# A change to a kernel

A Trainium2 kernel in raw Bass. Each change is traced through the code before it is run; then its result is given, and at the end why.

## The inputs

The reference program's inputs, by name, type and shape:

~~~text
x: float32 [16, 128, 1024]
ctx_4096: float32 [16, 128, 1024]
g_xattn: float32 [2]
g_ffn: float32 [2]
L0_ffn_base_W: float32 [1024, 1024]
L0_ffn_base_b: float32 [1024]
L0_ffn_router_W: float32 [15, 1024]
L0_ffn_router_b: float32 [15]
L0_ffn_A: float32 [8, 16, 1024]
L0_ffn_B: float32 [8, 1024, 16]
L0_ffn_expert_map: int32 [15]
L1_ffn_W: float32 [1024, 1024]
L1_ffn_b: float32 [1024]
L1_ffn_A: float32 [8, 1024, 16]
L1_ffn_B: float32 [8, 16, 1024]
L1_ffn_p_scores: float32 [8]
~~~

## The kernel

This version passes the check below. Parts that the changes do not touch are left out, as marked.

~~~python
import numpy as np
import concourse.bass as bass
from concourse import mybir
from contextlib import ExitStack
FP = mybir.dt.float32
FR = mybir.dt.float32r
ALU = mybir.AluOpType
ACT = mybir.ActivationFunctionType
AX = mybir.AxisListType
B, L, D = 16, 128, 1024
P = 128
KT = D // P
HALF = 512
E, R = 8, 16
ER = E * R
NR = 2 * E - 1
AR = ER + NR + 1
TOPK = int(2 * np.log(L))
assert TOPK == 9
LN_EPS, EPS, C_CLAMP, LORA_SCALE = 1e-5, 1e-6, 0.5, 2.0
NEG, NEG_TEST = -3.0e38, -1.0e38
(F_CYC, F_CYC_V, F_NEG, F_NEG_V, I_CORR_A, I_CORR_B, I_CYC_A, I_CYC_B, I_NEG_A, I_NEG_B, LAST_ROW,
# ... lines 23 to 46 left out
    def __init__(self, eng, sem, per):
        self.eng, self.sem, self.per = eng, sem, per
    def begin(self, b):
        self.base, self.n = b * self.per, 0
    def add(self, ins):
        self.n += 1
        ins.then_inc(self.sem, 1)
    def wait(self):
        self.eng.wait_ge(self.sem, self.base + self.n)
    def end(self):
        assert self.n == self.per, (self.n, self.per)
def exact3(nc, out, stat, mov, start, stop):
    nc.tensor.matmul(out, stat[1], mov[0], start=start, stop=False)
    nc.tensor.matmul(out, stat[0], mov[1], start=False, stop=False)
    return nc.tensor.matmul(out, stat[0], mov[0], start=False, stop=stop)
def correlation_and_routed_ffn(nc, x, ctx_in, g_x, g_f, w_t, bias, ar_t, rb, b_t, emap, consts, x2_dram):
    ctx = ExitStack()
    with ctx:
        def sb(name, shape, dt=FP):
            return ctx.enter_context(nc.sbuf_tensor(name, shape, dt))
        def pb(name, cols):
            return ctx.enter_context(nc.psum_tensor(name, [P, cols], FP))
        def sem(name):
            return ctx.enter_context(nc.semaphore(name))
# ... lines 71 to 143 left out
        SPLITS = [(w_t[k], D, wh[:, k, :], wl[:, k, :]) for k in range(KT)]
# ... lines 145 to 147 left out
        def staged(n):
            cols = SPLITS[n][1]
            v = stage[n % 2][:, 0:cols]
            return v if cols == D else v.rearrange("p (k a) -> p k a", a=AR)
        block = ctx.enter_context(nc.Block())
        def whole_loop(eng, first, body, last):
            first()
            with eng.Fori(0, (B - 2) // 2) as p:
                for s in (1, 2):
                    body(p * 2 + s, s % 2, p + (s // 2))
            body(B - 1, (B - 1) % 2, (B - 1) // 2)
            last()
        @block.sync
        def _(sp):
            sp.dma_start(cst[:, :, :], consts).then_inc(consts_in, 16)
            sp.dma_start(gates[:, 0:1], g_x[0:1].partition_broadcast(P)).then_inc(gates_in, 16)
            sp.dma_start(gates[:, 1:2], g_f[0:1].partition_broadcast(P)).then_inc(gates_in, 16)
            for s in range(2):
                sp.dma_start(cs[s][:, :], ctx_in[s]).then_inc(c_in[s], 16)
                sp.dma_start(xs[s][:, :], x[s]).then_inc(x_in[s], 16)
            sp.dma_start(gbias[:, :], bias.partition_broadcast(P)).then_inc(gbias_in, 16)
            sp.dma_start(rbb[:, :], rb.partition_broadcast(P)).then_inc(small_in, 16)
            sp.dma_start(mapi[:, :], emap.partition_broadcast(P)).then_inc(small_in, 16)
            for n in range(2):
                sp.dma_start(staged(n), SPLITS[n][0]).then_inc(stage_in[n], 16)
            def swaps(b):
                for src, dst, made, swap in ((kc, kcs, kc_sb, swap_c), (kn, kns, kn_sb, swap_n)):
                    sp.wait_ge(made, b + 1)
                    sp.dma_start(dst[0:P // 2, :], src[P // 2:P, :]).then_inc(swap, 16)
                    sp.dma_start(dst[P // 2:P, :], src[0:P // 2, :]).then_inc(swap, 16)
            def body(b, s, half):
                swaps(b)
                sp.wait_ge(x2_ready, b)
                sp.dma_start(x2_dram[b - 1], x2[:, :]).then_inc(x2_out, 16)
            def reload(b, s):
                sp.wait_ge(out_mm, b + 1)
                sp.dma_start(cs[s][:, :], ctx_in[b + 2]).then_inc(c_in[s], 16)
                sp.wait_ge(x1_ready, b + 1)
                sp.dma_start(xs[s][:, :], x[b + 2]).then_inc(x_in[s], 16)
            swaps(0)
            for n in range(2, len(SPLITS)):
                sp.wait_ge(stage_hi, n - 1)
                sp.wait_ge(stage_lo, n - 1)
                sp.dma_start(staged(n), SPLITS[n][0]).then_inc(stage_in[n % 2], 16)
            reload(0, 0)
            with sp.Fori(0, (B - 4) // 2) as p:
                for s in (1, 2):
                    body(p * 2 + s, s % 2, None)
                    reload(p * 2 + s, s % 2)
            body(B - 3, 1, None)
            reload(B - 3, 1)
            body(B - 2, 0, None)
            body(B - 1, 1, None)
            sp.wait_ge(x2_ready, B)
            sp.dma_start(x2_dram[B - 1], x2[:, :]).then_inc(x2_out, 16)
            sp.wait_ge(x2_out, 16 * B)
        @block.gpsimd
        def _(pool):
            chl, chf = Chain(pool, pool_l, 1), Chain(pool, pool_f, 1)
            nc.gpsimd.memset(pows[:, :], -0.5).then_inc(pow_ready, 1)
            def rstd(mv, rs, made, ready, ch, b):
                ch.begin(b)
                pool.wait_ge(made, b + 1)
                pool.nop(nofuse=True)
                ch.add(nc.gpsimd.tensor_scalar(rs[:, :], mv[:, 1:2], LN_EPS, None, ALU.add))
                ch.wait()
                nc.gpsimd.tensor_tensor(rs[:, :], rs[:, :], pows[:, :], ALU.pow).then_inc(ready, 1)
                ch.end()
            def l0(b):
                pool.wait_ge(mask_ready, b + 1)
                pool.wait_ge(e_done, b + 1)
                nc.gpsimd.tensor_tensor(wm[:, :], wm[:, :], ew[:, :], ALU.mult).then_inc(w_ready, 1)
            def x1_bias(b, s):
                pool.wait_ge(x1_ready, b + 1)
                pool.wait_ge(gb_ready, 1)
                if not (isinstance(b, int) and b == 0):
                    pool.wait_ge(x2_ready, b)
                nc.gpsimd.tensor_tensor(x1b[:, :], x1[s][:, :], gbias[:, :], ALU.add).then_inc(x1b_ready, 1)
            pool.wait_ge(pow_ready, 1)
            rstd(mv0, rs0, mv0_ready, rs0_ready, chl, 0)
            l0(0)
            rstd(mv0, rs0, mv0_ready, rs0_ready, chl, 1)
            with pool.Fori(0, (B - 2) // 2) as p:
                for s in (1, 2):
                    b = p * 2 + s
                    rstd(mv1, rs1, mv1_ready, rs1_ready, chf, b - 1)
                    x1_bias(b - 1, (s - 1) % 2)
                    l0(b)
                    rstd(mv0, rs0, mv0_ready, rs0_ready, chl, b + 1)
            for b in (B - 1, B):
                rstd(mv1, rs1, mv1_ready, rs1_ready, chf, b - 1)
                x1_bias(b - 1, (b - 1) % 2)
                if b < B:
                    l0(b)
        @block.scalar
        def _(act):
            def setup():
                act.wait_ge(gates_in, 32)
                nc.scalar.activation(tg[:, :], gates[:, :], ACT.Tanh).then_inc(tanh_done, 1)
            def split_weights():
                for n, (_, _, hi, _) in enumerate(SPLITS):
                    act.wait_ge(stage_in[n % 2], 16 * (n // 2 + 1))
                    nc.scalar.activation(hi, staged(n), ACT.Copy).then_inc(stage_hi, 1)
# ... lines 251 to 271 left out
            def wt_out(b):
                act.wait_ge(wt_mm, b + 1)
                nc.scalar.activation(wts[:, :], ps_x[:, :], ACT.Copy).then_inc(wt_sb, 1)
            def yt_out(b):
                act.wait_ge(yt_mm, b + 1)
                if not (isinstance(b, int) and b == 0):
                    act.wait_ge(main_mm, b)
                nc.scalar.activation(yh[:, :, :], ps_x[:, :].rearrange("p (k t) -> p k t", t=P),
                                     ACT.Copy).then_inc(yt_hi, 1)
            def router_exp(b):
                act.wait_ge(lm_ready, b + 1)
                nc.scalar.activation(pe_[:, :], lg[:, :], ACT.Exp, bias=nlm[:, 0:1],
                                     accum_out=psum_[:, 0:1]).then_inc(pexp, 1)
            def ht_out(b):
                act.wait_ge(ht_mm, b + 1)
                if not (isinstance(b, int) and b == 0):
                    act.wait_ge(lora_mm, b)
                nc.scalar.activation(hth[:, :], ps_t[:, 0:P], ACT.Copy).then_inc(ht_hi, 1)
            def first():
                setup()
                k_out(0)
                corr_exp(0)
                wt_out(0)
                split_weights()
            def body(b, s, half):
                k_out(b)
                yt_out(b - 1)
                corr_exp(b)
                wt_out(b)
                router_exp(b - 1)
                ht_out(b - 1)
            def last():
                yt_out(B - 1)
                router_exp(B - 1)
                ht_out(B - 1)
# ... lines 307 to 312 left out
                def step(ins):
                    n[0] += 1
                    ins.then_inc(setup_dve, 1)
# ... lines 316 to 325 left out
            def split_weights():
                for n, (_, _, hi, lo) in enumerate(SPLITS):
                    dve.wait_ge(stage_hi, n + 1)
                    nc.vector.tensor_tensor(lo, staged(n), hi.bitcast(FP), ALU.subtract).then_inc(stage_lo, 1)
            def stats(src, mv, ready, ch):
                for h in range(2):
                    ch.add(nc.vector.bn_stats(bn[:, h, :], src[:, h * HALF:(h + 1) * HALF]))
                ch.wait()
                dve.nop(nofuse=True)
                nc.vector.bn_aggr(mv[:, :], bn[:, :, :]).then_inc(ready, 1)
# ... lines 336 to 353 left out
            def yt_low(b):
                dve.wait_ge(yt_hi, b + 1)
                nc.vector.tensor_tensor(yl[:, :, :], ps_x[:, :].rearrange("p (k t) -> p k t", t=P),
                                        yh[:, :, :].bitcast(FP), ALU.subtract).then_inc(yt_lo, 1)
            def products(b):
                dve.wait_ge(q_mm, b + 1)
                dve.wait_ge(kc_sb, b + 1)
                if not (isinstance(b, int) and b == 0):
                    dve.wait_ge(out_mm, b)
                chl.add(nc.vector.tensor_tensor(pa[:, :], ps_y[:, :], kc[:, :], ALU.mult))
                dve.wait_ge(swap_c, 32 * (b + 1))
                nc.vector.tensor_tensor(pbm[:, :], ps_y[:, :], kcs[:, :], ALU.mult).then_inc(prod_ab, 1)
# ... lines 366 to 450 left out
            def ht_low(b):
                dve.wait_ge(ht_hi, b + 1)
                nc.vector.tensor_tensor(htl[:, :], ps_t[:, 0:P], hth[:, :].bitcast(FP),
                                        ALU.subtract).then_inc(ht_lo, 1)
# ... lines 455 to 462 left out
            def first():
                setup()
                ln_x(0, 0, 0)
                products(0)
                top_lags(0)
                split_weights()
                conv(0, 0)
                ln_x(1, 1, 0)
# ... lines 471 to 483 left out
            def last():
                ln_x1(B - 1, (B - 1) % 2)
                yt_low(B - 1)
                router(B - 1)
                ht_low(B - 1)
                x2_out_step(B - 1)
# ... lines 490 to 498 left out
            def cols(h):
                return slice(h * HALF, (h + 1) * HALF)
            def transform(out, mat, data, done):
                for h in range(2):
                    ins = nc.tensor.matmul(out[:, cols(h)], cst[:, mat, :], data[:, cols(h)], start=True, stop=True)
                ins.then_inc(done, 1)
# ... lines 505 to 515 left out
            def correlate(b):
                pe.wait_ge(prod_ab, b + 1)
                for g in range(KT):
                    blk = slice(g * P, (g + 1) * P)
                    nc.tensor.matmul(ps_y[:, blk], pa[:, blk], cst[:, I_CORR_A, :], start=True, stop=False)
                    ins = nc.tensor.matmul(ps_y[:, blk], pbm[:, blk], cst[:, I_CORR_B, :], start=False, stop=True)
                ins.then_inc(corr_mm, 1)
            def weights_back(b):
                pe.wait_ge(w_ready, b + 1)
                for g in range(KT):
                    blk = slice(g * P, (g + 1) * P)
                    ins = nc.tensor.transpose(ps_x[:, blk], wm[:, blk], cst[:, IDENT, :])
                ins.then_inc(wt_mm, 1)
# ... lines 529 to 541 left out
            def transpose_y(b):
                pe.wait_ge(y_ready, b + 1)
                for g in range(KT):
                    blk = slice(g * P, (g + 1) * P)
                    ins = nc.tensor.transpose(ps_x[:, blk], y[:, blk], cst[:, IDENT, :])
                ins.then_inc(yt_mm, 1)
# ... lines 548 to 559 left out
            def transpose_h(b):
                pe.wait_ge(hw_ready, b + 1)
                nc.tensor.transpose(ps_t[:, 0:P], hw[:, :], cst[:, IDENT, :]).then_inc(ht_mm, 1)
            def lora(b):
                pe.wait_ge(ht_lo, b + 1)
                for h in range(2):
                    ins = exact3(nc, ps_f[:, cols(h)], (hth[:, :], htl[:, :]), (bh[:, cols(h)], bl[:, cols(h)]),
                                 False, True)
                ins.then_inc(lora_mm, 1)
            def first():
                pe.wait_ge(consts_in, 16)
                forward(0, 0, 0)
                pe.wait_ge(kn_sb, 1)
                correlate(0)
                weights_back(0)
                convolve(0, 0)
            def body(b, s, half):
                forward(b, s, half)
                pe.wait_ge(kn_sb, b + 1)
                transpose_y(b - 1)
                correlate(b)
                ffn_main(b - 1)
                weights_back(b)
                transpose_h(b - 1)
                lora(b - 1)
                convolve(b, s)
            def last():
                pe.wait_ge(wn_prod, B)
                transpose_y(B - 1)
                ffn_main(B - 1)
                transpose_h(B - 1)
                lora(B - 1)
            whole_loop(pe, first, body, last)
def attention_and_clamped_ffn(nc, ctx_in, ctx_t, g_x, g_f, w_t, bias, a_t, b_t, pscores, consts, x2_dram, out):
    ctx = ExitStack()
    with ctx:
        def sb(name, shape, dt=FP):
            return ctx.enter_context(nc.sbuf_tensor(name, shape, dt))
        def pb(name, cols):
            return ctx.enter_context(nc.psum_tensor(name, [P, cols], FP))
        def sem(name):
            return ctx.enter_context(nc.semaphore(name))
        TILES = D // P
        GT = 2
        GROUPS = TILES // GT
        GC = GT * P
        ident = sb("ident2", [P, P])
        wh, wl = sb("w1_hi", [P, KT, D], FR), sb("w1_lo", [P, KT, D], FR)
        ah, al = sb("a1_hi", [P, KT, ER], FR), sb("a1_lo", [P, KT, ER], FR)
        bh, bl = sb("b1_hi", [P, D], FR), sb("b1_lo", [P, D], FR)
        zbias = sb("z_bias", [P, D])
        pbc = sb("p_scores_b", [P, E])
        gates, tg = sb("gates2", [P, 2]), sb("tanh_gates2", [P, 2])
        pow_n, pow_p = sb("minus_half", [P, 1]), sb("plus_half", [P, 2])
        x2 = [sb(f"x2in_{s}", [P, D]) for s in range(2)]
        c = sb("ctx_stage", [P, D])
        q = sb("ln_out", [P, D])
        ch = [sb(f"c_hi_{s}", [P, D], FR) for s in range(2)]
        cl = [sb(f"c_lo_{s}", [P, D], FR) for s in range(2)]
        qh = [sb(f"q_hi_{s}", [P, D], FR) for s in range(2)]
        ql = [sb(f"q_lo_{s}", [P, D], FR) for s in range(2)]
        vh, vl = sb("v_t_hi", [P, KT, P], FR), sb("v_t_lo", [P, KT, P], FR)
        pr = [sb(f"probs_{s}", [P, D]) for s in range(2)]
        pth = [sb(f"probs_t_hi_{s}", [P, KT, GC], FR) for s in range(2)]
        ptl = [sb(f"probs_t_lo_{s}", [P, KT, GC], FR) for s in range(2)]
        nmx = sb("neg_row_max", [P, TILES])
        rsum = sb("row_sum", [P, TILES])
        rinv = sb("row_inv", [P, TILES])
        x3 = [sb(f"x3_{s}", [P, D]) for s in range(2)]
        z = sb("z", [P, D])
        yh, yl = sb("y_t_hi", [P, KT, P], FR), sb("y_t_lo", [P, KT, P], FR)
        bn = sb("bn2", [P, 2, 6])
        mv2, mv3 = sb("mean_var_x2", [P, 2]), sb("mean_var_x3", [P, 2])
        rs2, rs3 = sb("rstd_x2", [P, 1]), sb("rstd_x3", [P, 1])
        us = sb("u_scaled", [P, ER])
        uth, utl = sb("u_t_hi", [P, P], FR), sb("u_t_lo", [P, P], FR)
        nrm = sb("square_sums", [P, 4])
        nrt = sb("norm_roots", [P, 2])
        gam = sb("gamma", [P, 1])
        x4 = sb("x4", [P, D])
        ps_s = [pb(f"ps_s{s}", D) for s in range(2)]
        ps_t = [pb(f"ps_t{s}", HALF) for s in range(2)]
        ps_o = pb("ps_o", HALF)
        ps_f = pb("ps_f2", HALF)
        const_in, gates_in, small_in = sem("const2_in"), sem("gates2_in"), sem("small2_in")
        x2_in = [sem("x2_in0"), sem("x2_in1")]
        c_in, ct_in = sem("c2_in"), sem("ct2_in")
        stage_in = [sem("stage2_in0"), sem("stage2_in1")]
        stage_hi, stage_lo = sem("stage2_hi"), sem("stage2_lo")
        tanh_done, pow_ready, out_done = sem("tanh2_done"), sem("pow2_ready"), sem("out_done")
        mv2_r, mv3_r, rs2_r, rs3_r = sem("mv2_r"), sem("mv3_r"), sem("rs2_r"), sem("rs3_r")
        q_r, q_hi, q_lo = sem("q2_r"), sem("q2_hi"), sem("q2_lo")
        c_hi, c_lo, v_hi, v_lo = sem("c2_hi"), sem("c2_lo"), sem("v2_hi"), sem("v2_lo")
        s_mm, t_mm, av_mm = sem("s_mm"), sem("t_mm"), sem("av_mm")
        yt_mm, z_mm, u_mm, ut_mm, m_mm = sem("yt2_mm"), sem("z_mm"), sem("u_mm"), sem("ut_mm"), sem("m_mm")
        max_r, exp_r, inv_r, prob_r = sem("max_r"), sem("exp_r"), sem("inv_r"), sem("prob_r")
        t_hi, t_lo, x3_r = sem("t_hi"), sem("t_lo"), sem("x3_r")
        y_r, yt_hi, yt_lo = sem("y2_r"), sem("yt2_hi"), sem("yt2_lo")
        u_r, ut_hi, ut_lo = sem("u_r"), sem("ut_hi"), sem("ut_lo")
        m_sb, sq_m, z_r, sq_z, root_r, zm_r, x4_r = (sem("m_sb"), sem("sq_m"), sem("z_r"), sem("sq_z"),
                                                     sem("root_r"), sem("z_plus_m"), sem("x4_r"))
        dve_q, dve_y, dve_g = sem("dve_q"), sem("dve_y"), sem("dve_g")
        pool_q, pool_y, pool_n = sem("pool_q"), sem("pool_y"), sem("pool_n")
        stage = [x4, z]
        SPLITS = [(w_t[k], wh[:, k, :], wl[:, k, :]) for k in range(KT)]
        SPLITS += [(b_t, bh[:, :], bl[:, :]), (a_t, ah[:, :, :].rearrange("p k a -> p (k a)"),
                                               al[:, :, :].rearrange("p k a -> p (k a)"))]
        block = ctx.enter_context(nc.Block())
        def fixed(b, below):
            return isinstance(b, int) and b < below
        def cols(h):
            return slice(h * HALF, (h + 1) * HALF)
        def all_batches(eng, batch):
            batch(0, 0, 0, False, False, True)
            batch(1, 1, 1, True, False, True)
            with eng.Fori(0, (B - 4) // 2) as p:
                for s in (0, 1):
                    batch(p * 2 + (s + 2), s, p + (s + 1), True, True, True)
            batch(B - 2, 0, (B - 1) // 2, True, True, True)
            batch(B - 1, 1, B // 2, True, True, False)
        @block.sync
        def _(sp):
            sp.dma_start(x2[0][:, :], x2_dram[0]).then_inc(x2_in[0], 16)
            sp.dma_start(c[:, :], ctx_in[0]).then_inc(c_in, 16)
            sp.dma_start(gates[:, 0:1], g_x[1:2].partition_broadcast(P)).then_inc(gates_in, 16)
            sp.dma_start(gates[:, 1:2], g_f[1:2].partition_broadcast(P)).then_inc(gates_in, 16)
            sp.dma_start(ident[:, :], consts[:, IDENT, :]).then_inc(const_in, 16)
            sp.dma_start(x2[1][:, :], x2_dram[1]).then_inc(x2_in[1], 16)
            for n in range(2):
                sp.dma_start(stage[n][:, :], SPLITS[n][0]).then_inc(stage_in[n], 16)
            sp.dma_start(zbias[:, :], bias.partition_broadcast(P)).then_inc(small_in, 16)
            sp.dma_start(pbc[:, :], pscores.partition_broadcast(P)).then_inc(small_in, 16)
            def load_ctx_t(b):
                sp.wait_ge(c_lo, b + 1)
                sp.dma_start(c[:, :].rearrange("p (k c) -> p k c", c=P), ctx_t[b]).then_inc(ct_in, 16)
            def load_ctx(b):
                sp.wait_ge(v_lo, b)
                sp.dma_start(c[:, :], ctx_in[b]).then_inc(c_in, 16)
            def load_x2(b, s):
                sp.wait_ge(x3_r, GROUPS * (b - 1))
                sp.dma_start(x2[s][:, :], x2_dram[b]).then_inc(x2_in[s], 16)
            def store(b):
                sp.wait_ge(x4_r, b + 1)
                sp.dma_start(out[b], x4[:, :]).then_inc(out_done, 16)
            load_ctx_t(0)
            for n in range(2, len(SPLITS)):
                if n == 6:
                    load_ctx(1)
                    load_ctx_t(1)
                sp.wait_ge(stage_hi, n - 1)
                sp.wait_ge(stage_lo, n - 1)
                sp.dma_start(stage[n % 2][:, :], SPLITS[n][0]).then_inc(stage_in[n % 2], 16)
            def batch(b, s, half_next, ffn, fin, more):
                if fin:
                    store(b - 2)
                if ffn and more:
                    load_x2(b + 1, 1 - s)
                    load_ctx(b + 1)
                    load_ctx_t(b + 1)
            all_batches(sp, batch)
            store(B - 2)
            store(B - 1)
            sp.wait_ge(out_done, 16 * B)
        @block.gpsimd
        def _(pool):
            chq, chy, chn = Chain(pool, pool_q, 2), Chain(pool, pool_y, 1), Chain(pool, pool_n, 1)
            nc.gpsimd.memset(pow_n[:, :], -0.5).then_inc(pow_ready, 1)
            nc.gpsimd.memset(pow_p[:, :], 0.5).then_inc(pow_ready, 1)
            pool.wait_ge(pow_ready, 2)
            def rstd_x2(b):
                chq.begin(b)
                pool.wait_ge(mv2_r, b + 1)
                pool.nop(nofuse=True)
                chq.add(nc.gpsimd.tensor_scalar(rs2[:, :], mv2[:, 1:2], LN_EPS, None, ALU.add))
                chq.wait()
                chq.add(nc.gpsimd.tensor_tensor(rs2[:, :], rs2[:, :], pow_n[:, :], ALU.pow))
                chq.wait()
                pool.nop(nofuse=True)
                nc.gpsimd.tensor_scalar(rs2[:, :], rs2[:, :], float(L) ** -0.5, None, ALU.mult).then_inc(rs2_r, 1)
                chq.end()
            def low_parts(b, s):
                pool.wait_ge(q_hi, b + 1)
                nc.gpsimd.tensor_tensor(ql[s][:, :], q[:, :], qh[s][:, :].bitcast(FP), ALU.subtract).then_inc(q_lo, 1)
                pool.wait_ge(c_hi, b + 1)
                nc.gpsimd.tensor_tensor(cl[s][:, :], c[:, :], ch[s][:, :].bitcast(FP),
                                        ALU.subtract).then_inc(c_lo, 1)
            def v_low(b):
                pool.wait_ge(v_hi, b + 1)
                nc.gpsimd.tensor_tensor(vl[:, :, :], c[:, :].rearrange("p (k c) -> p k c", c=P),
                                        vh[:, :, :].bitcast(FP), ALU.subtract).then_inc(v_lo, 1)
            def normalise(b, n):
                pool.wait_ge(inv_r, TILES * b + n + 1)
                pool.nop(nofuse=True)
                nc.gpsimd.tensor_scalar(pr[n % 2][:, :], pr[n % 2][:, :], rinv[:, n:n + 1], tg[:, 0:1],
                                        ALU.mult, ALU.mult).then_inc(prob_r, 1)
            def rstd_x3(b):
                chy.begin(b)
                pool.wait_ge(mv3_r, b + 1)
                pool.nop(nofuse=True)
                chy.add(nc.gpsimd.tensor_scalar(rs3[:, :], mv3[:, 1:2], LN_EPS, None, ALU.add))
                chy.wait()
                nc.gpsimd.tensor_tensor(rs3[:, :], rs3[:, :], pow_n[:, :], ALU.pow).then_inc(rs3_r, 1)
                chy.end()
            def roots(b):
                chn.begin(b)
                pool.wait_ge(sq_z, 2 * (b + 1))
                pool.wait_ge(sq_m, 2 * (b + 1))
                chn.add(nc.gpsimd.tensor_tensor(nrt[:, :], nrm[:, 0:2], nrm[:, 2:4], ALU.add))
                chn.wait()
                nc.gpsimd.tensor_tensor(nrt[:, :], nrt[:, :], pow_p[:, :], ALU.pow).then_inc(root_r, 1)
                chn.end()
            def batch(b, s, half_next, ffn, fin, more):
                for n in range(TILES - 1):
                    if n == 0 and fin:
                        roots(b - 2)
                    if n == 2:
                        v_low(b)
                        if ffn:
                            rstd_x3(b - 1)
                    if n == 4 and more:
                        rstd_x2(b + 1)
                    normalise(b, n + 1)
                    if n == 4 and more:
                        low_parts(b + 1, 1 - s)
                if more:
                    normalise(b + 1, 0)
            rstd_x2(0)
            low_parts(0, 0)
            pool.wait_ge(tanh_done, 1)
            normalise(0, 0)
            all_batches(pool, batch)
            roots(B - 2)
            rstd_x3(B - 1)
            roots(B - 1)
        @block.scalar
        def _(act):
            def high_parts(b, s):
                act.wait_ge(q_r, b + 1)
                if not fixed(b, 2):
                    act.wait_ge(s_mm, TILES * (b - 1))
                nc.scalar.activation(qh[s][:, :], q[:, :], ACT.Copy).then_inc(q_hi, 1)
                act.wait_ge(c_in, 16 * (b + 1))
                nc.scalar.activation(ch[s][:, :], c[:, :], ACT.Copy).then_inc(c_hi, 1)
            def v_high(b):
                act.wait_ge(ct_in, 16 * (b + 1))
                if not fixed(b, 1):
                    act.wait_ge(av_mm, GROUPS * b)
                nc.scalar.activation(vh[:, :, :], c[:, :].rearrange("p (k c) -> p k c", c=P),
                                     ACT.Copy).then_inc(v_hi, 1)
            def exps(b, n):
                act.wait_ge(max_r, TILES * b + n + 1)
                if not (fixed(b, 1) and n < 2):
                    act.wait_ge(t_mm, 2 * TILES * b + 2 * (n - 1))
                nc.scalar.activation(pr[n % 2][:, :], ps_s[n % 2][:, :], ACT.Exp, bias=nmx[:, n:n + 1],
                                     accum_out=rsum[:, n:n + 1]).then_inc(exp_r, 1)
            def tile_high(b, n):
                g = n // GT
                for h in range(2):
                    act.wait_ge(t_mm, 2 * (TILES * b + n) + h + 1)
                    if n % GT == 0 and not (fixed(b, 1) and g < 2):
                        act.wait_ge(av_mm, GROUPS * b + g - 1)
                    nc.scalar.activation(pth[g % 2][:, 4 * h:4 * h + 4, (n % GT) * P:(n % GT + 1) * P],
                                         ps_t[h][:, :].rearrange("p (k t) -> p k t", t=P),
                                         ACT.Copy).then_inc(t_hi, 1)
            def y_high(b):
                for h in range(2):
                    act.wait_ge(yt_mm, 2 * b + h + 1)
                    if not fixed(b, 1):
                        act.wait_ge(z_mm, 2 * b)
                    nc.scalar.activation(yh[:, 4 * h:4 * h + 4, :],
                                         ps_t[h][:, :].rearrange("p (k t) -> p k t", t=P),
                                         ACT.Copy).then_inc(yt_hi, 1)
            def u_high(b):
                act.wait_ge(ut_mm, b + 1)
                if not fixed(b, 1):
                    act.wait_ge(m_mm, 2 * b)
                nc.scalar.activation(uth[:, :], ps_f[:, 0:P], ACT.Copy).then_inc(ut_hi, 1)
            def m_out(b, h):
                act.wait_ge(m_mm, 2 * b + h + 1)
                if not fixed(b, 1) and h == 0:
                    act.wait_ge(out_done, 16 * b)
                    act.wait_ge(root_r, b)
                nc.scalar.activation(x4[:, cols(h)], ps_f[:, :], ACT.Copy).then_inc(m_sb, 1)
                act.wait_ge(m_sb, 2 * b + h + 1)
                nc.scalar.activation(ps_f[:, :], ps_f[:, :], ACT.Square,
                                     accum_out=nrm[:, 2 * h + 1:2 * h + 2]).then_inc(sq_m, 1)
            def z_squares(b, h):
                act.wait_ge(z_r, 2 * b + h + 1)
                nc.scalar.activation(ps_f[:, :], z[:, cols(h)], ACT.Square,
                                     accum_out=nrm[:, 2 * h:2 * h + 1]).then_inc(sq_z, 1)
            def split(n):
                act.wait_ge(stage_in[n % 2], 16 * (n // 2 + 1))
                nc.scalar.activation(SPLITS[n][1], stage[n % 2][:, :], ACT.Copy).then_inc(stage_hi, 1)
            def batch(b, s, half_next, ffn, fin, more):
                for n in range(TILES):
                    if n == 7 and ffn:
                        z_squares(b - 1, 0)
                    tile_high(b, n)
                    if n < TILES - 2:
                        exps(b, n + 2)
                    elif more:
                        exps(b + 1, n + 2 - TILES)
                    if n == 0 and fin:
                        z_squares(b - 2, 1)
                    if n == 1:
                        v_high(b)
                    if n == 3 and ffn:
                        y_high(b - 1)
                    if n == 4 and more:
                        high_parts(b + 1, 1 - s)
                    if n == 4 and ffn:
                        u_high(b - 1)
                    if n == 5 and ffn:
                        m_out(b - 1, 0)
                        m_out(b - 1, 1)
                    if not ffn:
                        for m in range(n, n + 1 if n < TILES - 1 else len(SPLITS)):
                            split(m)
            act.wait_ge(gates_in, 32)
            nc.scalar.activation(tg[:, :], gates[:, :], ACT.Tanh).then_inc(tanh_done, 1)
            high_parts(0, 0)
            exps(0, 0)
            exps(0, 1)
            all_batches(act, batch)
            z_squares(B - 2, 1)
            y_high(B - 1)
            u_high(B - 1)
            m_out(B - 1, 0)
            m_out(B - 1, 1)
            z_squares(B - 1, 0)
            z_squares(B - 1, 1)
        @block.vector
        def _(dve):
            chq, chy, chg = Chain(dve, dve_q, 2), Chain(dve, dve_y, 2), Chain(dve, dve_g, 4)
            def stats(src, mv, ready, ch):
                for h in range(2):
                    ch.add(nc.vector.bn_stats(bn[:, h, :], src[:, cols(h)]))
                ch.wait()
                dve.nop(nofuse=True)
                nc.vector.bn_aggr(mv[:, :], bn[:, :, :]).then_inc(ready, 1)
            def x2_stats(b, s, half):
                chq.begin(b)
                dve.wait_ge(x2_in[s], 16 * (half + 1))
                stats(x2[s], mv2, mv2_r, chq)
                chq.end()
            def ln_x2(b, s):
                dve.wait_ge(rs2_r, b + 1)
                if not fixed(b, 2):
                    dve.wait_ge(yt_mm, 2 * (b - 1))
                nc.vector.tensor_scalar(q[:, :], x2[s][:, :], mv2[:, 0:1], rs2[:, 0:1],
                                        ALU.subtract, ALU.mult).then_inc(q_r, 1)
            def x3_stats(b, s):
                chy.begin(b)
                dve.wait_ge(x3_r, GROUPS * (b + 1))
                stats(x3[s], mv3, mv3_r, chy)
                chy.end()
            def ln_x3(b, s, last):
                dve.wait_ge(rs3_r, b + 1)
                dve.wait_ge(q_lo, b + 1 if last else b + 2)
                nc.vector.tensor_scalar(q[:, :], x3[s][:, :], mv3[:, 0:1], rs3[:, 0:1],
                                        ALU.subtract, ALU.mult).then_inc(y_r, 1)
            def row_max(b, n):
                dve.wait_ge(s_mm, TILES * b + n + 1)
                if not fixed(b, 1):
                    dve.wait_ge(exp_r, TILES * (b - 1) + n + 1)
                nc.vector.tensor_reduce(nmx[:, n:n + 1], ps_s[n % 2][:, :], AX.X, ALU.max,
                                        negate=True).then_inc(max_r, 1)
            def inverse_sum(b, n):
                dve.wait_ge(exp_r, TILES * b + n + 1)
                if not fixed(b, 1):
                    dve.wait_ge(prob_r, TILES * (b - 1) + n + 1)
                nc.vector.reciprocal(rinv[:, n:n + 1], rsum[:, n:n + 1]).then_inc(inv_r, 1)
            def tile_low(b, n):
                g = n // GT
                for h in range(2):
                    dve.wait_ge(t_hi, 2 * (TILES * b + n) + h + 1)
                    part = (slice(None), slice(4 * h, 4 * h + 4), slice((n % GT) * P, (n % GT + 1) * P))
                    nc.vector.tensor_tensor(ptl[g % 2][part], ps_t[h][:, :].rearrange("p (k t) -> p k t", t=P),
                                            pth[g % 2][part].bitcast(FP), ALU.subtract).then_inc(t_lo, 1)
            def residual(b, s, g):
                dve.wait_ge(av_mm, GROUPS * b + g + 1)
                if g == 0 and not fixed(b, 2):
                    dve.wait_ge(x4_r, b - 1)
                part = slice(g * GC, (g + 1) * GC)
                nc.vector.tensor_tensor(x3[s][:, part], ps_o[:, 0:GC], x2[s][:, part], ALU.add).then_inc(x3_r, 1)
            def y_low(b):
                for h in range(2):
                    dve.wait_ge(yt_hi, 2 * b + h + 1)
                    nc.vector.tensor_tensor(yl[:, 4 * h:4 * h + 4, :],
                                            ps_t[h][:, :].rearrange("p (k t) -> p k t", t=P),
                                            yh[:, 4 * h:4 * h + 4, :].bitcast(FP), ALU.subtract).then_inc(yt_lo, 1)
            def add_bias(b, h):
                dve.wait_ge(z_mm, 2 * b + h + 1)
                if not fixed(b, 1) and h == 0:
                    dve.wait_ge(x4_r, b)
                nc.vector.tensor_tensor(z[:, cols(h)], ps_f[:, :], zbias[:, cols(h)], ALU.add).then_inc(z_r, 1)
            def scale_u(b):
                dve.wait_ge(u_mm, b + 1)
                nc.vector.tensor_tensor(us[:, :].rearrange("p (e r) -> p e r", r=R),
                                        ps_f[:, 0:ER].rearrange("p (e r) -> p e r", r=R),
                                        pbc[:, :].unsqueeze(2).to_broadcast([P, E, R]), ALU.mult).then_inc(u_r, 1)
            def u_low(b):
                dve.wait_ge(ut_hi, b + 1)
                nc.vector.tensor_tensor(utl[:, :], ps_f[:, 0:P], uth[:, :].bitcast(FP),
                                        ALU.subtract).then_inc(ut_lo, 1)
            def finish(b, s):
                chg.begin(b)
                dve.wait_ge(root_r, b + 1)
                chg.add(nc.vector.tensor_scalar(gam[:, :], nrt[:, 1:2], EPS, None, ALU.add))
                chg.wait()
                chg.add(nc.vector.reciprocal(gam[:, :], gam[:, :]))
                chg.wait()
                chg.add(nc.vector.tensor_scalar(gam[:, :], gam[:, :], nrt[:, 0:1], C_CLAMP, ALU.mult, ALU.mult))
                chg.wait()
                chg.add(nc.vector.tensor_scalar(gam[:, :], gam[:, :], 1.0, None, ALU.min))
                chg.wait()
                chg.end()
                nc.vector.scalar_tensor_tensor(x4[:, :], x4[:, :], gam[:, 0:1], z[:, :],
                                               ALU.mult, ALU.add).then_inc(zm_r, 1)
                dve.wait_ge(zm_r, b + 1)
                nc.vector.scalar_tensor_tensor(x4[:, :], x4[:, :], tg[:, 1:2], x3[s][:, :],
                                               ALU.mult, ALU.add).then_inc(x4_r, 1)
            def split(n):
                dve.wait_ge(stage_hi, n + 1)
                nc.vector.tensor_tensor(SPLITS[n][2], stage[n % 2][:, :], SPLITS[n][1].bitcast(FP),
                                        ALU.subtract).then_inc(stage_lo, 1)
            def batch(b, s, half_next, ffn, fin, more):
                for n in range(TILES):
                    if n == 7 and ffn:
                        add_bias(b - 1, 0)
                    if n < TILES - 1:
                        inverse_sum(b, n + 1)
                    elif more:
                        inverse_sum(b + 1, 0)
                    tile_low(b, n)
                    if n < TILES - 2:
                        row_max(b, n + 2)
                    elif more:
                        row_max(b + 1, n + 2 - TILES)
                    if n == 0 and fin:
                        add_bias(b - 2, 1)
                    if n == 1 and fin:
                        finish(b - 2, s)
                    if n == 1 and ffn:
                        residual(b - 1, 1 - s, 3)
                        x3_stats(b - 1, 1 - s)
                    if n == 2 and ffn:
                        ln_x3(b - 1, 1 - s, False)
                    if n in (3, 5, 7):
                        residual(b, s, (n - 3) // 2)
                    if n == 3 and ffn:
                        y_low(b - 1)
                    if n == 3 and more:
                        x2_stats(b + 1, 1 - s, half_next)
                    if n == 4 and more:
                        ln_x2(b + 1, 1 - s)
                    if n == 4 and ffn:
                        scale_u(b - 1)
                        u_low(b - 1)
                    if not ffn:
                        for m in range(n, n + 1 if n < TILES - 1 else len(SPLITS)):
                            split(m)
            x2_stats(0, 0, 0)
            ln_x2(0, 0)
            row_max(0, 0)
            row_max(0, 1)
            inverse_sum(0, 0)
            dve.wait_ge(tanh_done, 1)
            dve.wait_ge(small_in, 32)
            all_batches(dve, batch)
            add_bias(B - 2, 1)
            finish(B - 2, 0)
            residual(B - 1, 1, 3)
            x3_stats(B - 1, 1)
            ln_x3(B - 1, 1, True)
            y_low(B - 1)
            scale_u(B - 1)
            u_low(B - 1)
            add_bias(B - 1, 0)
            add_bias(B - 1, 1)
            finish(B - 1, 1)
        @block.tensor
        def _(pe):
            def scores(b, s, n):
                if n == 0:
                    pe.wait_ge(q_lo, b + 1)
                    pe.wait_ge(c_lo, b + 1)
                if not (fixed(b, 1) and n < 2):
                    pe.wait_ge(exp_r, TILES * b + n - 1)
                blk = slice(n * P, (n + 1) * P)
                for h in range(2):
                    ins = exact3(nc, ps_s[n % 2][:, cols(h)], (ch[s][:, blk], cl[s][:, blk]),
                                 (qh[s][:, cols(h)], ql[s][:, cols(h)]), True, True)
                ins.then_inc(s_mm, 1)
            def transposes(b, n, behind_y):
                pe.wait_ge(prob_r, TILES * b + n + 1)
                for h in range(2):
                    if behind_y:
                        pe.wait_ge(yt_lo, 2 * (b - 1) + h + 1)
                    elif not (fixed(b, 1) and n == 0):
                        pe.wait_ge(t_lo, 2 * (TILES * b + n) + h - 1)
                    for k in range(4):
                        src = pr[n % 2][:, (4 * h + k) * P:(4 * h + k + 1) * P]
                        ins = nc.tensor.transpose(ps_t[h][:, k * P:(k + 1) * P], src, ident[:, :])
                    ins.then_inc(t_mm, 1)
            def values(b, g, part):
                if part == 0:
                    pe.wait_ge(v_lo, b + 1)
                    pe.wait_ge(t_lo, 2 * (TILES * b + GT * (g + 1)))
                    if not (fixed(b, 1) and g == 0):
                        pe.wait_ge(x3_r, GROUPS * b + g)
                for k in range(4 * part, 4 * part + 4):
                    ins = exact3(nc, ps_o[:, 0:GC], (vh[:, k, :], vl[:, k, :]),
                                 (pth[g % 2][:, k, :], ptl[g % 2][:, k, :]), k == 0, k == KT - 1)
                if part == 1:
                    ins.then_inc(av_mm, 1)
            def transposes_y(b, tiles_before):
                pe.wait_ge(y_r, b + 1)
                for h in range(2):
                    pe.wait_ge(t_lo, 2 * tiles_before + h - 1)
                    for k in range(4):
                        ins = nc.tensor.transpose(ps_t[h][:, k * P:(k + 1) * P],
                                                  q[:, (4 * h + k) * P:(4 * h + k + 1) * P], ident[:, :])
                    ins.then_inc(yt_mm, 1)
            def u_product(b):
                pe.wait_ge(yt_lo, 2 * (b + 1))
                pe.wait_ge(stage_lo, len(SPLITS))
                if not fixed(b, 1):
                    pe.wait_ge(sq_z, 2 * b)
                for k in range(KT):
                    ins = exact3(nc, ps_f[:, 0:ER], (yh[:, k, :], yl[:, k, :]), (ah[:, k, :], al[:, k, :]),
                                 k == 0, k == KT - 1)
                ins.then_inc(u_mm, 1)
            def transpose_u(b):
                pe.wait_ge(u_r, b + 1)
                nc.tensor.transpose(ps_f[:, 0:P], us[:, :], ident[:, :]).then_inc(ut_mm, 1)
            def m_product(b, h):
                if h == 0:
                    pe.wait_ge(ut_lo, b + 1)
                else:
                    pe.wait_ge(sq_m, 2 * b + 1)
                exact3(nc, ps_f[:, :], (uth[:, :], utl[:, :]), (bh[:, cols(h)], bl[:, cols(h)]),
                       True, True).then_inc(m_mm, 1)
            def z_product(b, h, ks):
                if ks[0] == 0:
                    if h == 0:
                        pe.wait_ge(sq_m, 2 * b + 2)
                    else:
                        pe.wait_ge(sq_z, 2 * b + 1)
                for k in ks:
                    ins = exact3(nc, ps_f[:, :], (yh[:, k, :], yl[:, k, :]),
                                 (wh[:, k, cols(h)], wl[:, k, cols(h)]), k == 0, k == KT - 1)
                if ks[-1] == KT - 1:
                    ins.then_inc(z_mm, 1)
            def batch(b, s, half_next, ffn, fin, more):
                for n in range(TILES):
                    if n < TILES - 2:
                        scores(b, s, n + 2)
                    elif more:
                        scores(b + 1, 1 - s, n + 2 - TILES)
                    transposes(b, n, ffn and n == 4)
                    if ffn and n == 3:
                        transposes_y(b - 1, TILES * b + 4)
                    if ffn and n == 4:
                        u_product(b - 1)
                    if ffn and n == 5:
                        m_product(b - 1, 0)
                    if ffn and n == 6:
                        z_product(b - 1, 0, range(0, 5))
                    if ffn and n == 7:
                        z_product(b - 1, 1, range(0, 5))
                    if n < 2:
                        if ffn:
                            values(b - 1, GROUPS - 1, n)
                    else:
                        values(b, (n - 2) // 2, n % 2)
                    if ffn and n == 4:
                        transpose_u(b - 1)
                    if ffn and n == 5:
                        m_product(b - 1, 1)
                    if ffn and n == 6:
                        z_product(b - 1, 0, range(5, 8))
                    if ffn and n == 7:
                        z_product(b - 1, 1, range(5, 8))
            pe.wait_ge(const_in, 16)
            scores(0, 0, 0)
            scores(0, 0, 1)
            all_batches(pe, batch)
            values(B - 1, GROUPS - 1, 0)
            values(B - 1, GROUPS - 1, 1)
            transposes_y(B - 1, TILES * B)
            u_product(B - 1)
            transpose_u(B - 1)
            m_product(B - 1, 0)
            m_product(B - 1, 1)
            z_product(B - 1, 0, range(KT))
            z_product(B - 1, 1, range(KT))
def build(nc, t):
    x2_dram = nc.dram_tensor("x2_dram", [B, L, D], FP, kind="Internal").ap()
    correlation_and_routed_ffn(nc, t["x"], t["ctx"], t["g_xattn"], t["g_ffn"],
                               t["w0"].rearrange("(k p) o -> k p o", p=P), t["b0"],
                               t["ar0"].rearrange("(k p) a -> p k a", p=P), t["rb0"], t["B0"], t["emap"],
                               t["consts"], x2_dram)
    attention_and_clamped_ffn(nc, t["ctx"], t["ctx_t"].rearrange("b (k p) c -> b p k c", p=P), t["g_xattn"],
                              t["g_ffn"], t["w1"].rearrange("(k p) o -> k p o", p=P), t["b1"], t["A1"],
                              t["B1"], t["p_scores"], t["consts"], x2_dram, t["out"])
def kernel(x, ctx_4096, g_xattn, g_ffn, L0_ffn_base_W, L0_ffn_base_b, L0_ffn_router_W, L0_ffn_router_b, L0_ffn_A,
           L0_ffn_B, L0_ffn_expert_map, L1_ffn_W, L1_ffn_b, L1_ffn_A, L1_ffn_B, L1_ffn_p_scores):
    import concourse.bacc as _bacc
    from concourse.bass_utils import run_bass_kernel_spmd as _run
    a0 = np.asarray(L0_ffn_A).reshape(ER, D).T
    pad = np.zeros((D, 1), np.float32)
    a1 = np.asarray(L1_ffn_A).transpose(1, 0, 2).reshape(KT, P, ER)
    lay = {
        "x": x, "ctx": ctx_4096, "ctx_t": np.asarray(ctx_4096).transpose(0, 2, 1),
        "g_xattn": g_xattn, "g_ffn": g_ffn,
# ... lines 1176 to 1184 left out
    for name, a in lay.items():
        a = np.ascontiguousarray(a)
        arrays[f"in_{name}"] = a
        t[name] = nc.dram_tensor(f"in_{name}", a.shape, mybir.dt.from_np(a.dtype), kind="ExternalInput").ap()
    t["out"] = nc.dram_tensor("out_0", (B, L, D), FP, kind="ExternalOutput").ap()
# ... lines 1190 to 1193 left out
~~~

## The check

Each version is built for the chip and then run in the instruction-level simulator with its race detector on. The run must end, and the outputs must be finite and agree with the reference within bounds. A version can fail by a data race, a semaphore race, a deadlock, NaN or inf, wrong values, a read of memory that it has not written, or a refusal by the build. The simulator fills memory that was never written with NaN and refuses most reads of bytes that still belong to an earlier tile.

## Change 1, to the kernel above

~~~diff
--- before.py
+++ after.py
@@ -737,9 +737,10 @@
                 pool.nop(nofuse=True)
                 nc.gpsimd.tensor_scalar(rs2[:, :], rs2[:, :], float(L) ** -0.5, None, ALU.mult).then_inc(rs2_r, 1)
                 chq.end()
-            def low_parts(b, s):
+            def q_low(b, s):
                 pool.wait_ge(q_hi, b + 1)
                 nc.gpsimd.tensor_tensor(ql[s][:, :], q[:, :], qh[s][:, :].bitcast(FP), ALU.subtract).then_inc(q_lo, 1)
+            def c_low(b, s):
                 pool.wait_ge(c_hi, b + 1)
                 nc.gpsimd.tensor_tensor(cl[s][:, :], c[:, :], ch[s][:, :].bitcast(FP),
                                         ALU.subtract).then_inc(c_lo, 1)
@@ -770,21 +771,23 @@
                 chn.end()
             def batch(b, s, half_next, ffn, fin, more):
                 for n in range(TILES - 1):
+                    normalise(b, n + 1)
                     if n == 0 and fin:
                         roots(b - 2)
-                    if n == 2:
+                    if n == 1:
                         v_low(b)
-                        if ffn:
-                            rstd_x3(b - 1)
+                    if n == 2 and ffn:
+                        rstd_x3(b - 1)
+                    if n == 3 and more:
+                        c_low(b + 1, 1 - s)
+                        rstd_x2(b + 1)
                     if n == 4 and more:
-                        rstd_x2(b + 1)
-                    normalise(b, n + 1)
-                    if n == 4 and more:
-                        low_parts(b + 1, 1 - s)
+                        q_low(b + 1, 1 - s)
                 if more:
                     normalise(b + 1, 0)
             rstd_x2(0)
-            low_parts(0, 0)
+            q_low(0, 0)
+            c_low(0, 0)
             pool.wait_ge(tanh_done, 1)
             normalise(0, 0)
             all_batches(pool, batch)
@@ -793,12 +796,15 @@
             roots(B - 1)
         @block.scalar
         def _(act):
-            def high_parts(b, s):
+            def q_high(b, s):
                 act.wait_ge(q_r, b + 1)
                 if not fixed(b, 2):
                     act.wait_ge(s_mm, TILES * (b - 1))
                 nc.scalar.activation(qh[s][:, :], q[:, :], ACT.Copy).then_inc(q_hi, 1)
+            def c_high(b, s):
                 act.wait_ge(c_in, 16 * (b + 1))
+                if not fixed(b, 2):
+                    act.wait_ge(s_mm, TILES * (b - 1))
                 nc.scalar.activation(ch[s][:, :], c[:, :], ACT.Copy).then_inc(c_hi, 1)
             def v_high(b):
                 act.wait_ge(ct_in, 16 * (b + 1))
@@ -855,6 +861,8 @@
                     if n == 7 and ffn:
                         z_squares(b - 1, 0)
                     tile_high(b, n)
+                    if n == 5 and ffn:
+                        m_out(b - 1, 0)
                     if n < TILES - 2:
                         exps(b, n + 2)
                     elif more:
@@ -865,19 +873,21 @@
                         v_high(b)
                     if n == 3 and ffn:
                         y_high(b - 1)
-                    if n == 4 and more:
-                        high_parts(b + 1, 1 - s)
+                    if n == 3 and more:
+                        c_high(b + 1, 1 - s)
                     if n == 4 and ffn:
                         u_high(b - 1)
+                    if n == 4 and more:
+                        q_high(b + 1, 1 - s)
                     if n == 5 and ffn:
-                        m_out(b - 1, 0)
                         m_out(b - 1, 1)
                     if not ffn:
                         for m in range(n, n + 1 if n < TILES - 1 else len(SPLITS)):
                             split(m)
             act.wait_ge(gates_in, 32)
             nc.scalar.activation(tg[:, :], gates[:, :], ACT.Tanh).then_inc(tanh_done, 1)
-            high_parts(0, 0)
+            q_high(0, 0)
+            c_high(0, 0)
             exps(0, 0)
             exps(0, 1)
             all_batches(act, batch)
@@ -987,34 +997,37 @@
                 for n in range(TILES):
                     if n == 7 and ffn:
                         add_bias(b - 1, 0)
+                    if n in (4, 6):
+                        residual(b, s, n // 2 - 2)
+                    if n == 0 and ffn:
+                        residual(b - 1, 1 - s, 2)
+                    if n == 0 and fin:
+                        add_bias(b - 2, 1)
                     if n < TILES - 1:
                         inverse_sum(b, n + 1)
                     elif more:
                         inverse_sum(b + 1, 0)
-                    tile_low(b, n)
                     if n < TILES - 2:
                         row_max(b, n + 2)
                     elif more:
                         row_max(b + 1, n + 2 - TILES)
-                    if n == 0 and fin:
-                        add_bias(b - 2, 1)
-                    if n == 1 and fin:
-                        finish(b - 2, s)
+                    tile_low(b, n)
                     if n == 1 and ffn:
                         residual(b - 1, 1 - s, 3)
                         x3_stats(b - 1, 1 - s)
                     if n == 2 and ffn:
                         ln_x3(b - 1, 1 - s, False)
-                    if n in (3, 5, 7):
-                        residual(b, s, (n - 3) // 2)
+                    if n == 2 and fin:
+                        finish(b - 2, s)
                     if n == 3 and ffn:
                         y_low(b - 1)
                     if n == 3 and more:
                         x2_stats(b + 1, 1 - s, half_next)
+                    if n == 4 and ffn:
+                        scale_u(b - 1)
                     if n == 4 and more:
                         ln_x2(b + 1, 1 - s)
                     if n == 4 and ffn:
-                        scale_u(b - 1)
                         u_low(b - 1)
                     if not ffn:
                         for m in range(n, n + 1 if n < TILES - 1 else len(SPLITS)):
@@ -1027,6 +1040,7 @@
             dve.wait_ge(tanh_done, 1)
             dve.wait_ge(small_in, 32)
             all_batches(dve, batch)
+            residual(B - 1, 1, 2)
             add_bias(B - 2, 1)
             finish(B - 2, 0)
             residual(B - 1, 1, 3)
~~~

### Trace

**Step 1. The hunks, in order.**
- Pool definitions: `low_parts` becomes `q_low` (`ql`, `q`, `qh`; wait `q_hi`, inc `q_lo`) and `c_low` (`cl`, `c`, `ch`; wait `c_hi`, inc `c_lo`).
- Pool `batch`: `normalise(b, n + 1)` leads each trip; `v_low` goes from n=2 to n=1; `c_low(b+1)` and `rstd_x2(b+1)` run at n=3; `q_low(b+1)` at n=4. The prologue calls both halves.
- Act definitions: `high_parts` becomes `q_high` and `c_high`; `c_high` gains its own `s_mm` wait.
- Act `batch`: `m_out(b-1, 0)` goes before `exps` at n=5; `c_high(b+1)` moves to n=3; `q_high(b+1)` runs at n=4 after `u_high`. The prologue calls both halves.
- DVE `batch`: `residual` groups 0 and 1 at n=4 and 6, group 2 at n=0 of the next batch; `add_bias(b-2,1)` goes earlier; `row_max` precedes `tile_low`; `finish` moves to n=2; `scale_u` precedes `ln_x2`.
- DVE tail: `residual(B - 1, 1, 2)` is added.
- No hunk touches the sync block or the tensor block.

**Step 2. Pool prologue and the split.** `q_low(0,0)` then `c_low(0,0)` keep the old order. They need `q_hi` ≥ 1 and `c_hi` ≥ 1, which Act's `q_high(0,0)` and `c_high(0,0)` give. `c_in` is 16 from the first load of `c`. `c_lo` = 1 then releases `load_ctx_t(0)` on SP. Every name has its writer, and the operands are the old SBUF ones, with no PSUM operand on Pool. Closed by `c_high(0, 0)` standing before `exps(0, 0)`.

**Step 3. Pool in batch 0, trips 0 to 2.** `normalise(0,1)` needs `inv_r` ≥ 2, from DVE's `inverse_sum(0,1)` at n=0, which needs `exp_r` ≥ 2 from the Act prologue. At n=1, `normalise(0,2)` needs `inv_r` ≥ 3; that needs `exp_r` ≥ 3, given by `exps(0,2)` at Act n=0. `v_low(0)` then needs `v_hi` ≥ 1, from `v_high(0)` at Act n=1 once `ct_in` ≥ 16. PE's `values(0,0,0)` at n=2 waits for `v_lo` ≥ 1 and gets it. No cycle appears in these trips.

**Step 4. `row_max` before `tile_low`, batch 0.** Question: can DVE wait on a score that PE cannot make until `tile_low` has run? At n=0, `row_max(0,2)` waits for `s_mm` ≥ 3. PE issues `scores(0,0,2)` ahead of `transposes(0,0)`, and it waits for `exp_r` ≥ 1 only. At n=1, `scores(0,0,3)` comes behind `transposes(0,0)`, which needs `prob_r` ≥ 1. The next `transposes(0,1)` needs `t_lo` ≥ 1, and `tile_low(0,0)` has only `row_max(0,2)` ahead of it. At n=2, `row_max(0,4)` waits for `s_mm` ≥ 5; the PE work ahead of that score is `transposes(0,1)`, needing `t_lo` ≥ 2 at most, from trip 0. The swap is sound there.

**Step 5. `c_high(1)` at Act n=3 of batch 0.** Batch 0 is called as `batch(0, 0, 0, False, False, True)`: ffn False, more True. So `if n == 3 and more: c_high(b + 1, 1 - s)` runs as `c_high(1, 1)`. Its first wait is `act.wait_ge(c_in, 16 * (b + 1))`, that is `c_in` ≥ 32. The new `s_mm` wait is skipped by `fixed(1, 2)`.

Who raises `c_in` from 16 to 32? Only `load_ctx(1)`, which SP issues inside its split loop:
- n=2: wait `stage_hi` ≥ 1 and `stage_lo` ≥ 1, then load piece 2.
- n=3: both ≥ 2.
- n=4: both ≥ 3.
- n=5: both ≥ 4, then load piece 5.
- n=6: `if n == 6: load_ctx(1)`.

So the load is behind `sp.wait_ge(stage_hi, n - 1)` with n=5, hence behind `stage_hi` ≥ 4.

**Step 6. The count of `stage_hi` when Act gets there.** Its only increment is in Act's `split(n)`. With ffn False the splits run at the end of each trip: `for m in range(n, n + 1 if n < TILES - 1 else len(SPLITS))`. Trips 0, 1 and 2 give splits 0, 1 and 2, so `stage_hi` = 3. Trip 3 runs `tile_high(0,3)`, `exps(0,5)`, `c_high(1,1)`, and only then `split(3)`, which would give 4. Act waits for `c_in` ≥ 32 before `split(3)`; SP waits for `stage_hi` ≥ 4 before the DMA that gives `c_in` = 32.

Could anything else close this gap? SP's command stream is in order and its later `batch` calls come after the loop. The prologue has a single `ctx_in[0]` load. DVE's `split` raises only `stage_lo`, and its `split(3)` itself waits for `stage_hi` ≥ 4. In the earlier order the read of `c` stood at n=4, after `split(3)`, so `stage_hi` was 4. Here the two waits form a closed cycle, with no timing in it.

**Step 7. Does Act really reach that line without an earlier fault?** `exps(0,5)` needs `max_r` ≥ 6 and `t_mm` ≥ 8. `row_max(0,5)` at DVE n=3 is ahead of `tile_low(0,3)`, and `scores(0,0,5)` needs `exp_r` ≥ 4, from Act n=1. `transposes(0,3)` needs `prob_r` ≥ 4, from `normalise(0,4)`, which is the second operand of Pool trip 3; correction: it is the first call of Pool trip 3, before `c_low(1)`, so it does not depend on the stall. `values(0,0,*)` at PE n=2 and 3 needs `v_lo` ≥ 1, already given, and `t_lo` ≥ 4 from tiles 0 and 1. Act therefore arrives, and stops there.

Pool then stops at `c_low(1,1)` for want of `c_hi` ≥ 2. PE and DVE stop soon after.

**Step 8. Buffers written in those trips.** `c` is refilled by `load_ctx_t(0)` only after `c_lo` ≥ 1, and read by `v_high` after `ct_in`. `ps_t[h]` reuse is held by PE's `t_lo` waits. `ps_s[n % 2]` reuse is held by `exp_r`, and `exps` itself waits for `max_r`. No unordered access shows in these three trips.

**Step 9. Remaining places, briefly.** At batch b ≥ 1, `residual(b-1, 1-s, 2)` at n=0 precedes group 3 at n=1, and `values(b-1, 3, 0)` waits for `x3_r` ≥ 4(b-1)+3, which that call supplies. `finish(b-2)` at n=2 precedes `residual(b, s, 0)` at n=4, whose wait is `x4_r` ≥ b-1. The tail adds group 2 before group 3. The later `c_high` calls have `load_ctx(b+1)` gated only by `v_lo` and `x3_r` progress, outside the split loop. These later moves raise no comparable cycle.

**Step 10. Weighing.** The left-out parts belong to the top of the file, the first stage and `kernel`, and none can increment this stage's `c_in` or `stage_hi`. The cycle in steps 5 and 6 is certain on every schedule: Act holds `split(3)` behind `c_in` ≥ 32, and SP holds `load_ctx(1)` behind `stage_hi` ≥ 4. The forecast is a hang in batch 0 of the second stage.

Verdict before the run: it deadlocks (chance of passing: 2 in 100).

### Result

The version deadlocked.

~~~text
DeadlockException: Deadlock detected!
simulate(): machine quiescent with 55 timeline(s) still parked — deadlock:
  core 0 I-1738: parked on SemWait { wait: SyncWait { sync_type: semaphore, id: 173, ant_name: Some("stage2_hi"), wait_mode: sem_ge_imm, wait_value: Some(4), wait_reg: None }, receive_overhead_ns: 0 }
  core 0 I-1868: parked on SemWait { wait: SyncWait { sync_type: semaphore, id: 185, ant_name: Some("c2_hi"), wait_mode: sem_ge_imm, wait_value: Some(2), wait_reg: None }, receive_overhead_ns: 35 }
  core 0 I-2248: parked on SemWait { wait: SyncWait { sync_type: semaphore, id: 169, ant_name: Some("c2_in"), wait_mode: sem_ge_imm, wait_value: Some(32), wait_reg: None }, receive_overhead_ns: 8 }
  core 0 I-3073: parked on SemWait { wait: SyncWait { sync_type: semaphore, id: 173, ant_name: Some("stage2_hi"), wait_mode: sem_ge_imm, wait_value: Some(4), wait_reg: None }, receive_overhead_ns: 7 }
[cut]
~~~

## Trying a fix

Steps 5 and 6 found it. I-2248 parks on c2_in at 32, which `load_ctx(1)` must supply; I-1738 and I-3073 park on stage2_hi at 4, behind that wait; I-1868's c2_hi at 2 follows. The list of 55 is cut. The load must need only three splits.

~~~diff
--- before.py
+++ after.py
@@ -704,5 +704,5 @@
             load_ctx_t(0)
             for n in range(2, len(SPLITS)):
-                if n == 6:
+                if n == 5:
                     load_ctx(1)
                     load_ctx_t(1)
~~~

With n == 5, both context loads stand behind piece 4, which needs `stage_hi` and `stage_lo` at 3; trips 0 to 2 supply those. `load_ctx_t(1)` then needs `c_lo` at 2, from `c_low(1, 1)`, with no split needed. Pieces 3 and 4 are already issued, so `split(3)` can follow `c_high(1, 1)`. Load counts stay. The risk is a race or deadlock hidden in the later moves; recounted batches show none. Chance of passing: 90 in 100.

The patched version passed the check.

The run confirms the cause and the cure; the patched version was not run on a chip. Every moved line of the change stays. The patch also puts piece 5 behind `load_ctx_t(1)` and its wait for `c_lo` ≥ 2, as piece 6 was before. "The load must need only three splits" gives the upper limit: two or one (`n == 4` or `n == 3`) would also break the cycle. None (`n == 2`) would make another: piece 2 would stand behind `load_ctx_t(1)` and its wait for `c_lo` ≥ 2, whose supplier `c_low(1, 1)` waits for `c_high(1, 1)`, which comes after `split(2)` on Act. Placing `c_high(1, 1)` after `split(3)` on Act would be another way to break the cycle.

## Why change 1 failed

Each engine passes its waits in program order, so a wait is sound only if nothing that supplies its count stands behind it, directly or through another stream. The rule comes from the code and the message. Before the change, `high_parts(1, 1)` ran at n=4 on Act, after `split(3)`, and that order kept the streams apart. A chip would hang too: the Trainium skill's page on debugging hangs names unsatisfiable semaphore waits as a cause (not run).

The trace in hindsight. Steps 5 and 6 decided it, and they hold.

Step 4 is false in "has only `row_max(0,2)` ahead of it": `inverse_sum(0,1)`, waiting for `exp_r` ≥ 2, is ahead of `tile_low(0,0)` too.

Step 7 is false in "needs `prob_r` ≥ 4, from `normalise(0,4)`": the fourth increment comes from `normalise(0,3)`, in Pool trip 2; its self-correction kept the wrong call.

Step 9 is false in "gated only by `v_lo` and `x3_r` progress": from batch 2 on, `store(b - 2)` comes first on SP and waits for `x4_r` ≥ b-1. That count comes from `finish(b - 2)` at DVE n=2, which needs nothing from `c_high` of the same batch, and the patched version passed with that order kept.

The first result settles that Act reaches `c_high(1, 1)`. No deciding step rested on left-out lines or a guess.

To carry over. When a wait for a load moves earlier on one engine, find where the DMA stream issues that load, list every wait ahead of it, and check that none needs, directly or through another engine, an increment which now stands behind the moved wait, in the first batch above all.
